# A change to a kernel

A Trainium2 kernel in raw Bass. Each change is traced through the code before it is run; then its result is given, and at the end why.

## The inputs

From the reference program:

~~~python
kernel_name = 'mk_adj_preln_d4_adj_r2_c4ac04'
~~~

The reference program's inputs, by name, type and shape:

~~~text
x: float32 [64, 128, 256]
adj: int32 [128, 128]
L0_gnn_Wq: float32 [256, 256]
L0_gnn_bq: float32 [256]
L0_gnn_Wk: float32 [256, 256]
L0_gnn_bk: float32 [256]
L0_gnn_Wv: float32 [256, 256]
L0_gnn_bv: float32 [256]
L0_gnn_Wo: float32 [256, 256]
L0_gnn_bo: float32 [256]
L1_gnn_W: float32 [256, 512]
L1_gnn_b: float32 [256]
L2_gnn_W_heads: float32 [4, 256, 256]
L2_gnn_a_heads: float32 [4, 512]
L2_gnn_W_out: float32 [1024, 256]
L2_gnn_a_out: float32 [512]
L2_gnn_w1: float32 [256, 256]
L2_gnn_b1: float32 [256]
L2_gnn_w2: float32 [256, 256]
L2_gnn_b2: float32 [256]
L2_gnn_ln_gamma: float32 [256]
L2_gnn_ln_beta: float32 [256]
L3_gnn_W: float32 [256, 128]
L3_gnn_a: float32 [2, 128, 1]
~~~

## The kernel

This version passes the check below. Parts that the changes do not touch are left out, as marked.

~~~python
import numpy as np
import concourse.bass as bass
from concourse import mybir
from contextlib import ExitStack
FP32 = mybir.dt.float32
BF16 = mybir.dt.bfloat16
F32R = mybir.dt.float32r
INT32 = mybir.dt.int32
ALU = mybir.AluOpType
ACT = mybir.ActivationFunctionType
AX = mybir.AxisListType
N = 128
D = 256
KC = D // N
G = 2
# ... lines 16 to 26 left out
    def group(self, lag):
        g = self.t - lag
        there = not isinstance(g, int) or 0 <= g < self.groups
        return there, g, (self.phase - lag) % 2
    def quarter(self, lag):
        return (self.phase - lag) % 4
def run_steps(eng, groups, step, turn=2, deepest=3, begun=-2):
    first = (max(deepest, begun - 1) + turn) // turn * turn
    for t in range(begun, first):
        step(Step(t, t % turn, groups))
    with eng.Fori(first // turn, (groups - 2) // turn) as i:
        for u in range(turn):
            step(Step(i * turn + u, u, groups))
    for t in range((groups - 2) // turn * turn, groups + deepest):
        step(Step(t, t % turn, groups))
# ... lines 42 to 49 left out
def positive(n):
    return not isinstance(n, int) or n > 0
def build_program(nc, x, adj, L0_gnn_Wq, L0_gnn_bq, L0_gnn_Wk, L0_gnn_bk, L0_gnn_Wv, L0_gnn_bv, L0_gnn_Wo,
# ... lines 53 to 55 left out
    B = x.shape[0]
    NG = B // G
# ... lines 58 to 61 left out
    with ctx:
        def sb(name, shape, dt=FP32):
            return ctx.enter_context(nc.sbuf_tensor(name, shape, dt))
        def sem(name):
            return ctx.enter_context(nc.semaphore(name))
        x_all = sb("x_all", [N, B, D])
# ... lines 68 to 78 left out
        low_rows = consts[:, N + 4:N + 5]
        head_rows = consts[:, N + 5:].rearrange("p (h n) -> p h n", h=H2)
        ident_bf = sb("ident_bf", [N, N], BF16)
# ... lines 82 to 88 stand in the diff
        edge = sb("edge", [N, N])
        deg = sb("deg", [N, 1])
        edges = sb("edges", [N, 1])
# ... lines 92 to 142 left out
        with ExitStack() as early:
# ... lines 144 to 147 left out
            wout = sb_early("wout", [N, H2 * KC, D + 2])
            prod = sb_early("prod", [N, H2 * D])
            with ExitStack() as layer0:
# ... lines 151 to 157 stand in the diff
                kT = sb_0("kT", [N, KC, G, N])
                v1 = sb_0("v1", [N, 2, G, H0, DH])
                rsumT = sb_0("rsumT", [N, KC, G, N])
# ... lines 161 to 172 stand in the diff
        wh_hi = sb("wh_hi", [N, KC, H2, D], F32R)
        wh_lo = sb("wh_lo", [N, KC, H2, D], F32R)
        wout_hi = sb("wout_hi", [N, H2 * KC, D + 2], F32R)
# ... lines 176 to 178 left out
        bank = [ctx.enter_context(nc.psum_tensor(f"bank{i}", [N, 512], FP32)) for i in range(8)]
# ... lines 180 to 199 left out
        weights_T = sem("weights_T")
        weights_dve = sem("weights_dve")
        weights_act = sem("weights_act")
        late_setup = sem("late_setup")
        out_stored = sem("out_stored")
        class Pre:
            def __init__(self, k):
# ... lines 207 to 209 left out
                self.bias = sem(f"bias{k}")
                self.x = sem(f"x_done{k}")
        pre = [Pre(k) for k in range(4)]
# ... lines 213 to 219 left out
        def pre_dve(dve, k, at):
# ... lines 221 to 226 left out
            if k == 3 or early(k, g):
                dve.wait_ge(pre[k - 1].x, g + 1)
# ... lines 229 to 231 left out
        def stats_written(dve, k, at):
            there, k, g, p = pre_group(k, at, -2)
            if there:
                dve.wait_ge(pre[k].stats, g * 2 + 1)
# ... lines 236 to 243 left out
        def pre_pool(pool, k, at):
# ... lines 245 to 249 left out
            if early(k, g):
                pool.wait_ge(pre[k - 1].h, NG + g - 1)
            elif positive(g - 1):
                pool.wait_ge(s.h, g - 1)
            nc.gpsimd.tensor_tensor(var_eps[:, p, :], mv[:, p, :, 1], eps_tile[:, :], ALU.add).then_inc(s.norm, 1)
# ... lines 255 to 257 left out
            nc.gpsimd.tensor_tensor(mean_rstd[:, p, :], mv[:, p, :, 0], rstd[:, p, :], ALU.mult).then_inc(s.norm, 1)
            pool.wait_ge(s.norm, g * 4 + 3)
            nc.gpsimd.tensor_tensor(shift[:, p, :], mean_rstd[:, p, :], minus_one[:, :], ALU.mult).then_inc(s.norm, 1)
        def pre_act(act, k, at, lag=-1):
            there, k, g, p = pre_group(k, at, lag)
            if not there:
                return
            s = pre[k]
            act.wait_ge(s.norm, g * 4 + 4)
            for c in range(G):
                last = nc.scalar.activation(h[:, p, c, :], x_all[:, bass.ds(g * G + c, 1), :].rearrange("p a d -> p (a d)"),
                                            ACT.Relu, bias=shift[:, p, c:c + 1], scale=rstd[:, p, c:c + 1])
            last.then_inc(s.h, 1)
        def x_group(g):
            return x_all[:, bass.ds(g * G, G), :]
        def bias_pool(pool, k, at, row):
# ... lines 274 to 276 left out
            pool.wait_ge(pre[k].h, g + 1)
            nc.gpsimd.tensor_tensor(x_group(g), x_group(g), row[:, :, :].broadcast_to([N, G, D]), ALU.add).then_inc(pre[k].bias, 1)
# ... lines 279 to 293 left out
        av_full = sem("av_full")
        rsum0_step = sem("rsum0_step")
        rT_full = sem("rT_full")
# ... lines 297 to 308 stand in the diff
        hT2 = sem("hT2")
        f_full = sem("f_full")
        lr_step = sem("lr_step")
# ... lines 312 to 369 left out
        for dst, src in ((degb_row, L1_gnn_b), (b2_row, L2_gnn_b2),
                         (gamma_row, L2_gnn_ln_gamma), (beta_row, L2_gnn_ln_beta)):
# ... lines 372 to 386 left out
        def _(sp):
            sp.dma_start(consts[:, 0:N + 5], shape_consts[:, 0:N + 5]).then_inc(ident_loaded, 16)
            sp.dma_start(x_group(0), x_d[:, 0:G, :]).then_inc(x_loaded[0], 16)
            for i, w in enumerate((L0_gnn_Wq, L0_gnn_Wk, L0_gnn_Wv, L0_gnn_Wo)):
                sp.dma_start(raw[:, i], w.rearrange("(c p) d -> p c d", p=N)).then_inc(w_loaded[i], 16)
            sp.dma_start(x_group(1), x_d[:, G:2 * G, :]).then_inc(x_loaded[1], 16)
            sp.dma_start(bo_row[:, 0, :], L0_gnn_bo.partition_broadcast(N)).then_inc(rows_loaded, 16)
            for p in range(2):
                sp.wait_ge(x_loaded[p], 16)
                sp.dma_start(x_group(2 + p), x_d[:, (2 + p) * G:(3 + p) * G, :]).then_inc(x_loaded[p], 16)
# ... lines 397 to 407 left out
        def _(pool):
# ... lines 409 to 422 left out
            if PHASES > 1:
                pool.wait_ge(late_setup, LATE_DONE)
                def step1(at):
# ... lines 426 to 428 left out
            if PHASES > 2:
                def step2(at):
# ... lines 431 to 433 left out
                    if there:
                        pool.wait_ge(y_step, g * 3 + 3)
                        nc.gpsimd.tensor_tensor(var_y[:, :], mv_y[:, :, 1], eps_tile[:, :], ALU.add).then_inc(y_norm, 1)
# ... lines 437 to 447 left out
        def _(dve):
# ... lines 449 to 454 left out
            def key_weights():
                dve.wait_ge(weights_T, 2)
                nc.vector.tensor_copy(wkT_hi[:, :, :], bank[5][:, :].rearrange("p (c o) -> p c o", c=2)).then_inc(weights_dve, 1)
                dve.wait_ge(weights_act, 1)
                low_weights(4, wqT_lo, wqT_hi)
            def low_weights(i, lo, hi):
                nc.vector.tensor_tensor(lo[:, :, :], bank[i][:, :].rearrange("p (c o) -> p c o", c=2), hi[:, :, :].bitcast(FP32),
                                        ALU.subtract).then_inc(weights_dve, 1)
            def other_weights():
                dve.wait_ge(weights_dve, 1)
                low_weights(5, wkT_lo, wkT_hi)
                dve.wait_ge(weights_act, 2)
# ... lines 467 to 475 left out
            def value_bias():
                dve.wait_ge(weights_T, 4)
                nc.vector.tensor_copy(woT[:, :, :], bank[7][:, :].rearrange("p (c o) -> p c o", c=2)).then_inc(weights_dve, 1)
# ... lines 479 to 485 left out
            def output_bias():
                dve.wait_ge(weights_T, 5)
# ... lines 488 to 505 left out
            def late_product(t):
# ... lines 507 to 509 left out
                if 2 * H2 <= j < 4 * H2:
                    k = slice(j % H2 * KC, (j % H2 + 1) * KC)
                    late(nc.vector.tensor_tensor(prod4, wout[:, k, 0:D], a_out_rows[:, j // H2 - 2:j // H2 - 1, :].broadcast_to([N, KC, D]), ALU.mult))
                if 4 * H2 <= j < 4 * H2 + 2:
                    s = j - 4 * H2
                    late(nc.vector.tensor_tensor(prod3, w3[:, :, 0:F3], a3_rows[:, s:s + 1, :].broadcast_to([N, KC, F3]), ALU.mult))
            def late_sum(t):
# ... lines 517 to 520 left out
                    late(nc.vector.reduce_sum(wout[:, j % H2 * KC:(j % H2 + 1) * KC, D + j // H2 - 2], prod4, AX.X))
                if 4 * H2 <= j < 4 * H2 + 2:
                    late(nc.vector.reduce_sum(w3[:, :, F3 + j - 4 * H2], prod3, AX.X))
# ... lines 524 to 535 stand in the diff
                def probs_T(r):
                    dve.wait_ge(pT0_full, gb * 4 + r + 1)
                    if positive(gb) and r == 1:
# ... lines 539 to 558 left out
                if b:
# ... lines 560 to 562 left out
                    nc.vector.reciprocal(rsum0[:, :, :], sum0[:, pb]).then_inc(rsum0_step, 1)
                moments_dve(0, at)
                if b:
                    dve.wait_ge(rsum0_step, gb * 2 + 1)
                    nc.vector.tensor_scalar(rwide0[:, :, :].rearrange("p i (r e) -> p (i r) e", e=DH),
                                            rsum0[:, :, :].rearrange("p i r -> p (i r)").unsqueeze(2).broadcast_to([N, 4 * 4, DH]),
                                            poison[:, :], None, ALU.add).then_inc(rsum0_step, 1)
                    probs_T(3)
                n, gn, _ = at.group(-1)
                if n:
                    dve.wait_ge(hT0_hi, gn + 1)
                    nc.vector.tensor_tensor(hT_lo[:, :, :, :], bank[0][:, :].rearrange("p (k c n) -> p k c n", k=KC, c=G),
                                            hT_hi[:, :, :, :].bitcast(FP32), ALU.subtract).then_inc(hT0_lo, 1)
# ... lines 576 to 584 left out
                if b:
# ... lines 586 to 589 left out
                    nc.vector.tensor_tensor(att0T[:, :, :, :], bank[2][:, :].rearrange("p (k c n) -> p k c n", k=KC, c=G),
                                            rsumT[:, :, :, :], ALU.mult).then_inc(aT_ready, 1)
                def top(r):
# ... lines 593 to 596 left out
                    nc.vector.tensor_scalar(negtop0[:, r, :], negtop0[:, r, :], float(DH) ** -0.5, None, ALU.mult).then_inc(top0_step, 1)
# ... lines 598 to 602 left out
                if b and isinstance(gb, int) and gb == NG - 1:
                    low_weights1()
                if b:
                    dve.wait_ge(o_full, gb + 1)
                    dve.wait_ge(pre[0].bias, gb + 1)
                    nc.vector.tensor_tensor(x_group(gb), bank[3][:, :].rearrange("p (c d) -> p c d", c=G), x_group(gb),
                                            ALU.add).then_inc(pre[0].x, 1)
# ... lines 610 to 643 stand in the diff
                o2, go, po = at.group(2)
                l, gl, pl = at.group(3)
                e, ge, pe_ = at.group(4)
                def elu_head(i):
                    dve.wait_ge(hd2_exp, gm * 4 + i + 1)
                    nc.vector.tensor_scalar(em[:, i % 2], em[:, i % 2], 1.0, -1.0, ALU.min, ALU.add).then_inc(hd2_elu, 1)
# ... lines 650 to 652 left out
                def low_head(i, gm):
                    dve.wait_ge(hd2_hi, gm * 4 + i + 1)
                    nc.vector.tensor_tensor(headsT_lo[:, i].rearrange("p k c n -> p k (c n)"), em[:, i % 2],
                                            headsT_hi[:, i].rearrange("p k c n -> p k (c n)").bitcast(FP32), ALU.subtract).then_inc(hd2_lo, 1)
                def soft(c):
                    dve.wait_ge(scores2, g * 2 + c + 1)
                    nc.vector.scalar_tensor_tensor(probs[:, c], probs[:, c], LEAK2, probs[:, c], ALU.mult, ALU.max).then_inc(soft2, 1)
                    dve.wait_ge(soft2, g * 4 + c * 2 + 1)
                    nc.vector.tensor_reduce(negtop2[:, c, :], probs[:, c], AX.X, ALU.max, negate=True).then_inc(soft2, 1)
                def normalise(c):
# ... lines 663 to 665 left out
                    nc.vector.tensor_tensor(probs[:, c], probs[:, c], rsum2[:, c, :].unsqueeze(2).broadcast_to([N, H2, N]),
                                            ALU.mult).then_inc(soft2n, 1)
# ... lines 668 to 672 left out
                if f:
                    dve.wait_ge(hT2_high, g + 1)
                    nc.vector.tensor_tensor(hT2_lo[:, :, :, :], bank[0][:, :].rearrange("p (k c n) -> p k c n", k=KC, c=G),
                                            hT2_hi[:, :, :, :].bitcast(FP32), ALU.subtract).then_inc(hT2, 1)
                if e:
                    dve.wait_ge(y_full, ge + 1)
                    if positive(ge):
                        dve.wait_ge(pre[2].x, ge)
                    nc.vector.tensor_tensor(y[:, :], bank[7][:, :].rearrange("p (c d) -> p c d", c=G),
                                            b2_row[:, :, :].broadcast_to([N, G, D]), ALU.add).then_inc(y_step, 1)
# ... lines 683 to 685 left out
                if f:
# ... lines 687 to 691 left out
                    nc.vector.scalar_tensor_tensor(f_part[:, :], f_high[:, :].bitcast(FP32), low_rows[0:64], bank[0][0:64, 0:N],
                                                   ALU.mult, ALU.add).then_inc(lr_step, 1)
                    dve.wait_ge(lr_step, g * 4 + 2)
                    nc.vector.tensor_scalar(left[:, :], f_part[:, :], left_mul[0:64], left_add[0:64], ALU.mult, ALU.add)
                    nc.vector.tensor_scalar(right_rows[:, :], f_part[:, :], right_mul[0:64], right_add[0:64],
                                            ALU.mult, ALU.add).then_inc(lr_step, 1)
                    dve.wait_ge(lr_step, g * 4 + 3)
                    nc.vector.tensor_tensor(right[:, :, :], right_rows[:, :].unsqueeze(1).broadcast_to([64, H2, N]),
                                            head_rows[0:64], ALU.mult).then_inc(lr_step, 1)
                    if not positive(g):
                        for half in range(2):
                            heads = slice(2 * half, 2 * half + 2)
                            dve.wait_ge(w_hi, 4 + half)
                            nc.vector.tensor_tensor(wh_lo[:, :, heads], wh[:, :, heads], wh_hi[:, :, heads].bitcast(FP32),
                                                    ALU.subtract).then_inc(w_lo, 1)
                if l:
                    dve.wait_ge(scores3, gl + 1)
                    nc.vector.scalar_tensor_tensor(t3[:, 0], t3[:, 0], LEAK2, t3[:, 0], ALU.mult, ALU.max).then_inc(top3, 1)
# ... lines 710 to 748 left out
                if l:
                    dve.wait_ge(at3_exp, gl + 1)
                    nc.vector.tensor_scalar(em3[:, :, :, :], em3[:, :, :, :], 1.0, -1.0, ALU.min, ALU.add).then_inc(at3_elu, 1)
# ... lines 752 to 759 left out
                    nc.vector.tensor_tensor(outT_lo[:, :, :, :], outT[:, :, :, :], outT_hi[:, :, :, :].bitcast(FP32),
                                            ALU.subtract).then_inc(outT_ready, 1)
# ... lines 762 to 771 left out
                if l:
# ... lines 773 to 775 left out
                    nc.vector.tensor_tensor(uT_lo[:, :, :, :], uT[:, :, :, :], uT_hi[:, :, :, :].bitcast(FP32),
                                            ALU.subtract).then_inc(u_ready, 1)
                if e:
# ... lines 779 to 785 left out
                    dve.wait_ge(pre[2].bias, ge + 1)
                    for c in range(G):
                        xs = x_all[:, bass.ds(ge * G + c, 1), :].rearrange("p a d -> p (a d)")
                        last = nc.vector.scalar_tensor_tensor(xs, y[:, c, :], rstd_y[:, c:c + 1], xs, ALU.mult, ALU.add)
                    last.then_inc(pre[2].x, 1)
# ... lines 791 to 793 left out
                if isinstance(at.t, int) and at.t == 0:
                    dve.wait_ge(w_hi, 6)
                    nc.vector.tensor_tensor(flat(wout_lo), flat(wout), flat(wout_hi).bitcast(FP32), ALU.subtract).then_inc(w_lo, 1)
            def step3(at):
                n, gn, _ = at.group(-1)
# ... lines 799 to 802 left out
                if e:
                    dve.wait_ge(at4_full, ge + 1)
                    if positive(ge):
                        dve.wait_ge(pre[3].x, ge)
                    nc.vector.reciprocal(rsum4_c[:, :], sum4[:, pe_, :]).then_inc(rsum4, 1)
                if m:
                    dve.wait_ge(h3_ready, gm + 1)
                    xs = x_all[:, bass.ds(gm * G, G), F3:D]
                    nc.vector.tensor_tensor(xs, xs, h3[:, at.quarter(1), :, 0:F3], ALU.add)
                stats_written(dve, 3, at)
                if e:
                    dve.wait_ge(rsum4, ge + 1)
                    for c in range(G):
                        xs = x_all[:, bass.ds(ge * G + c, 1), 0:F3].rearrange("p a d -> p (a d)")
                        last = nc.vector.scalar_tensor_tensor(xs, bank[4][:, c * F3:(c + 1) * F3], rsum4_c[:, c:c + 1], xs, ALU.mult, ALU.add)
                    last.then_inc(pre[3].x, 1)
                moments_dve(3, at)
                if m:
                    dve.wait_ge(scores4, gm + 1)
                    nc.vector.scalar_tensor_tensor(t4[:, pm], t4[:, pm], LEAK3, t4[:, pm], ALU.mult, ALU.max).then_inc(soft4, 1)
                    dve.wait_ge(soft4, gm * 3 + 1)
                    nc.vector.tensor_tensor(t4[:, pm], t4[:, pm], neg3[:, :].unsqueeze(1).broadcast_to([N, G, N]), ALU.add).then_inc(soft4, 1)
# ... lines 825 to 827 left out
                if n:
                    dve.wait_ge(hT3_full, gn + 1)
                    if positive(gn):
                        dve.wait_ge(w3_full, gn)
                    nc.vector.tensor_copy(hT[:, :, :, :], bank[0][:, :].rearrange("p (k c n) -> p k c n", k=KC, c=G)).then_inc(hT3, 1)
            run_steps(dve, NG, step2, deepest=4, begun=0)
            run_steps(dve, NG, step3, 4, begun=LAST_BEGUN)
        @block.scalar
# ... lines 836 to 845 stand in the diff
                def probs_T(r):
                    act.wait_ge(pT0_full, gb * 4 + r + 1)
                    if positive(gb) and r == 0:
                        act.wait_ge(av_full, gb)
                    nc.scalar.copy(probsT[:, r], bank[2][:, :].rearrange("p (k n) -> p k n", k=4)).then_inc(pT0_act, 1)
                def exp(r, g, p):
# ... lines 852 to 854 left out
                    for i in range(4):
                        last = nc.scalar.activation(probs[:, r, i, :], bank[4 + r][:, i * N:(i + 1) * N], ACT.Exp,
                                                    bias=negtop0[:, r, i:i + 1], scale=float(DH) ** -0.5,
# ... lines 858 to 873 left out
                n, gn, _ = at.group(-1)
                if f:
# ... lines 876 to 878 left out
                    nc.scalar.copy(v1[:, p, :, :, :].rearrange("p c h e -> p (c h e)"), bank[1][:, :]).then_inc(v_ready, 1)
                if b:
                    probs_T(2)
                if n:
                    if not positive(gn):
                        high_weights(2, wvT_hi)
                    act.wait_ge(hT0_full, gn + 1)
                    if positive(gn):
                        act.wait_ge(v_full, gn)
                    nc.scalar.copy(hT_hi[:, :, :, :], bank[0][:, :].rearrange("p (k c n) -> p k c n", k=KC, c=G)).then_inc(hT0_hi, 1)
                if b:
# ... lines 890 to 892 left out
                    nc.scalar.copy(rsumT[:, :, :, :], bank[3][:, :].rearrange("p (k c n) -> p k c n", k=KC, c=G)).then_inc(rT_ready, 1)
                if isinstance(at.t, int) and at.t == NG:
                    high_weights1()
                ahead, ga, _ = at.group(-2)
                if ahead and positive(ga - 1) or isinstance(ga, int) and NG <= ga < NG + 2:
                    act.wait_ge(hT0_full, ga - 1)
                pre_act(act, 0, at, -2)
# ... lines 900 to 902 left out
            def high_weights(i, dst):
                act.wait_ge(weights_T, i + 1)
                nc.scalar.copy(dst[:, :, :], bank[4 + i][:, :].rearrange("p (c o) -> p c o", c=2)).then_inc(weights_act, 1)
            act.dma_start(adj_i[:, :], adj).then_inc(adj_loaded, 16)
            for dst, src in ((bq_c, L0_gnn_bq), (bk_c, L0_gnn_bk), (bv_c, L0_gnn_bv), (b1_c, L2_gnn_b1)):
                act.dma_start(dst[:, :], src).then_inc(rows_loaded, 16)
            act.wait_ge(pool_setup, 1)
            nc.scalar.copy(warm[:, :], pow_half[:, :])
# ... lines 911 to 935 stand in the diff
                o2, go, po = at.group(2)
                l, gl, pl = at.group(3)
                def project_out(j):
                    act.wait_ge(whs_full, g * 4 + j + 1)
                    nc.scalar.copy(whs[:, p, j // 2, j % 2 * 2 * D:(j % 2 + 1) * 2 * D], bank[1 + j % 2][:, :]).then_inc(whs_ready, 1)
# ... lines 941 to 946 left out
                def high_head(i, gm):
# ... lines 948 to 950 left out
                    nc.scalar.copy(headsT_hi[:, i].rearrange("p k c n -> p k (c n)"), em[:, i % 2]).then_inc(hd2_hi, 1)
# ... lines 952 to 963 left out
                def probs_T(c):
# ... lines 965 to 967 left out
                    nc.scalar.copy(probsT[:, c], bank[3 + c][:, :].rearrange("p (h n) -> p h n", h=H2)).then_inc(pT2_ready, 1)
                if f:
                    act.wait_ge(hT2_full, g + 1)
                    nc.scalar.copy(hT2_hi[:, :, :, :], bank[0][:, :].rearrange("p (k c n) -> p k c n", k=KC, c=G)).then_inc(hT2_high, 1)
                    if not positive(g):
                        act.wait_ge(o1_full, NG)
                        for half in range(2):
                            heads = slice(2 * half, 2 * half + 2)
                            nc.scalar.copy(wh_hi[:, :, heads], wh[:, :, heads]).then_inc(w_hi, 1)
# ... lines 977 to 983 left out
                if l:
# ... lines 985 to 989 left out
                    for c in range(G):
                        last = nc.scalar.activation(t3[:, 0, c, :], bank[7][:, c * N:(c + 1) * N], ACT.Identity,
                                                    bias=wh2[:, pl, c, D:D + 1])
# ... lines 993 to 1012 left out
                if l:
# ... lines 1014 to 1016 left out
                    nc.scalar.copy(p3T[:, :, :], bank[7][:, 0:G * N].rearrange("p (c n) -> p c n", c=G)).then_inc(pT3_ready, 1)
# ... lines 1018 to 1035 left out
                n, gn, _ = at.group(-1)
                if n and positive(gn - 1):
                    act.wait_ge(hT2_full, gn - 1)
# ... lines 1039 to 1054 left out
                if isinstance(at.t, int) and at.t == 0:
                    nc.scalar.copy(flat(wout_hi), flat(wout)).then_inc(w_hi, 1)
                if o2:
# ... lines 1058 to 1060 left out
                    nc.scalar.copy(wh2[:, po, 0, :], bank[5][:, 0:D + 2]).then_inc(wh2_act, 1)
                last_stage_step(at, 6, step3)
            def step3(at):
# ... lines 1064 to 1066 left out
                if m:
# ... lines 1068 to 1070 left out
                    for c in range(G):
                        last = nc.scalar.activation(t4[:, pm, c, :], bank[2][:, c * N:(c + 1) * N], ACT.Identity,
                                                    bias=h3[:, at.quarter(1), c, F3:F3 + 1])
                    last.then_inc(scores4, 1)
                if l:
# ... lines 1076 to 1078 left out
                    nc.scalar.copy(p4T[:, :, :], bank[3][:, 0:G * N].rearrange("p (c n) -> p c n", c=G)).then_inc(pT4_ready, 1)
                if f:
# ... lines 1081 to 1083 left out
                    nc.scalar.copy(h3[:, at.quarter(0)], bank[1][:, 0:G * (F3 + 2)].rearrange("p (c d) -> p c d", c=G)).then_inc(h3_ready, 1)
                n, gn, _ = at.group(-1)
                if n and positive(gn - 1):
                    act.wait_ge(hT3_full, gn - 1)
# ... lines 1088 to 1099 left out
        def _(pe):
            pe.wait_ge(ident_loaded, 16)
            for i in range(4):
# ... lines 1103 to 1106 left out
                last.then_inc(weights_T, 1)
            def value_bias():
                pe.wait_ge(dve_setup, BV_DONE)
                pe.wait_ge(weights_dve, 5)
                for k in range(KC):
                    last = nc.tensor.matmul(bank[2][:, 0:D], bv_wide[:, k, :], woT[:, k, :], start=(k == 0), stop=(k == KC - 1))
                last.then_inc(weights_T, 1)
            def transpose_group(dst, src):
                for k in range(KC):
                    for c in range(G):
                        last = nc.tensor.transpose(dst[:, (k * G + c) * N:(k * G + c + 1) * N], src[:, c, k * N:(k + 1) * N], ident)
                return last
            def neighbours(dst, column, stop):
                for c in range(G):
                    last = nc.tensor.matmul(dst[:, c * N:(c + 1) * N], column[:, c, :].broadcast_to([N, N]), ident, is_transpose=True,
                                            start=c == 0 or stop, stop=stop)
                return last
# ... lines 1124 to 1133 stand in the diff
                f, g, p = at.group(0)
                b, gb, pb = at.group(1)
                def project_T(dst, w_hi, w_lo):
                    for o in range(KC):
                        for k in range(KC):
                            for w, src in ((w_hi, hT_hi), (w_lo, hT_hi), (w_hi, hT_lo)):
                                last = nc.tensor.matmul(dst[:, o * G * N:(o + 1) * G * N], w[:, k, o * N:(o + 1) * N],
                                                        src[:, k].rearrange("p c n -> p (c n)"),
                                                        start=(k == 0 and w is w_hi and src is hT_hi), stop=(k == KC - 1 and src is hT_lo))
# ... lines 1143 to 1149 left out
                def probs_T(r):
# ... lines 1151 to 1153 left out
                    if positive(gb) and r == 1:
                        pe.wait_ge(pre[0].x, gb)
# ... lines 1156 to 1162 left out
                if f:
# ... lines 1164 to 1166 left out
                    if not positive(g):
                        pe.wait_ge(weights_act, 1)
# ... lines 1169 to 1176 left out
                if f:
                    pe.wait_ge(q_ready, g + 1)
                    if not positive(g):
                        pe.wait_ge(weights_act, 2)
# ... lines 1181 to 1186 left out
                n, gn, pn = at.group(-1)
                if n:
                    pe.wait_ge(pre[0].h, gn + 1)
                    if positive(gn):
                        pe.wait_ge(k_ready, gn)
                    transpose_group(bank[0], h[:, pn]).then_inc(hT0_full, 1)
# ... lines 1193 to 1230 left out
                if b:
                    pe.wait_ge(aT_ready, gb + 1)
                    for c in range(G):
                        for k in range(KC):
                            last = nc.tensor.matmul(bank[3][:, c * D:(c + 1) * D], att0T[:, k, c, :], woT[:, k, :],
                                                    start=(k == 0), stop=(k == KC - 1))
# ... lines 1237 to 1275 stand in the diff
                o2, go, po = at.group(2)
                l, gl, pl = at.group(3)
                e, ge, pe_ = at.group(4)
                def features():
                    first = True
                    for c in range(G):
                        cols = slice((1 - c) * DH, (3 - c) * DH)
                        for k in range(KC):
                            for w, src in ((wf_hi, hT2_hi), (wf_lo, hT2_hi), (wf_hi, hT2_lo)):
                                last = nc.tensor.matmul(bank[0][0:2 * DH, 0:N], w[:, k, cols], src[:, k, c, :], start=first,
                                                        stop=(c == G - 1 and k == KC - 1 and src is hT2_lo))
# ... lines 1287 to 1332 left out
                def second_ffn():
                    pe.wait_ge(u_ready, ge * 2 + 2)
                    for c in range(G):
                        for k in range(KC):
                            for src, w in ((uT_hi, ffn2_hi), (uT_hi, ffn2_lo), (uT_lo, ffn2_hi)):
                                last = nc.tensor.matmul(bank[7][:, c * D:(c + 1) * D], src[:, k, c, :], w[:, k, :], start=False,
                                                        stop=(c == G - 1 and k == KC - 1 and src is uT_lo))
                    last.then_inc(y_full, 1)
                def scores():
# ... lines 1342 to 1347 stand in the diff
                        rows = slice(c * 32, (c + 1) * 32)
                        nc.tensor.matmul(bank[1 + c][:, :], left[rows, :], right[rows].rearrange("p h n -> p (h n)"),
                                         start=False, stop=True).then_inc(s2_full, 1)
# ... lines 1351 to 1369 left out
                def first_ffn():
                    pe.wait_ge(outT_ready, gl * 2 + 2)
                    for o in range(KC):
                        for k in range(KC):
                            for w, src in ((ffn1_hi, outT_hi), (ffn1_lo, outT_hi), (ffn1_hi, outT_lo)):
                                last = nc.tensor.matmul(bank[7][:, o * G * N:(o + 1) * G * N], w[:, k, o * N:(o + 1) * N],
                                                        src[:, k].rearrange("p c n -> p (c n)"),
                                                        start=(k == 0 and w is ffn1_hi and src is outT_hi), stop=(k == KC - 1 and src is outT_lo))
                    last.then_inc(u_full, 1)
                if f:
                    pe.wait_ge(pre[2].h, g + 1)
# ... lines 1381 to 1388 stand in the diff
                        if positive(gm):
                            pe.wait_ge(hd2_elu, gm * 8 - 2 + 2 * c)
# ... lines 1391 to 1438 left out
            def step3(at):
                n, gn, pn = at.group(-1)
# ... lines 1441 to 1464 left out
                if l:
                    pe.wait_ge(pT4_ready, gl + 1)
                    if positive(gl):
                        pe.wait_ge(pre[3].x, gl)
# ... lines 1469 to 1471 left out
                if n:
                    pe.wait_ge(pre[3].h, gn + 1)
                    if positive(gn):
                        pe.wait_ge(hT3, gn)
# ... lines 1476 to 1506 left out
~~~

## The check

Each version is built for the chip and then run in the instruction-level simulator with its race detector on. The run must end, and the outputs must be finite and agree with the reference within bounds. A version can fail by a data race, a semaphore race, a deadlock, NaN or inf, wrong values, a read of memory that it has not written, or a refusal by the build. The simulator fills memory that was never written with NaN and refuses most reads of bytes that still belong to an earlier tile.

## Change 1, to the kernel above

~~~diff
--- before.py
+++ after.py
@@ -82,7 +82,7 @@
         ones = sb("ones", [N, N])
         adj_i = sb("adj_i", [N, N], INT32)
         adj_f = sb("adj_f", [N, N])
-        adjT = sb("adjT", [N, N])
+        adjT_hi, adjT_lo = [sb(name, [N, N], F32R) for name in ("adjT_hi", "adjT_lo")]
         hide0 = sb("hide0", [N, 4, N], BF16)
         hide2 = sb("hide2", [N, 4, N], BF16)
         neg3 = sb("neg3", [N, N])
@@ -151,7 +151,6 @@
                 sb_0 = taker(layer0)
                 wqT_hi, wqT_lo, wkT_hi, wkT_lo, wvT_hi, wvT_lo = [
                     sb_0(f"w{w}T_{part}", [N, KC, D], F32R) for w in "qkv" for part in ("hi", "lo")]
-                woT = sb_0("woT", [N, KC, D])
                 hT_hi = sb_0("hT_hi", [N, KC, G, N], F32R)
                 hT_lo = sb_0("hT_lo", [N, KC, G, N], F32R)
                 qT = sb_0("qT", [N, KC, G, N])
@@ -161,12 +160,13 @@
                 att0T = sb_0("att0T", [N, KC, G, N])
                 rwide0 = sb_0("rwide0", [N, 4, 4 * DH])
                 bv_wide = sb_0("bv_wide", [N, KC, N])
+                woT = sb_0("woT", [N, KC, D])
             with ExitStack() as layer1:
                 sb_1 = taker(layer1)
-                w1T_hi = sb_1("w1T_hi", [N, 2 * KC, D], F32R)
-                w1T_lo = sb_1("w1T_lo", [N, 2 * KC, D], F32R)
-                hd = sb_1("hd", [N, 2, G, D])
-                hdT_hi, hdT_lo, ahT_hi, ahT_lo = [sb_1(name, [N, 2, KC, G, N], F32R) for name in ("hdT_hi", "hdT_lo", "ahT_hi", "ahT_lo")]
+                w1T_hi = sb_1("w1T_hi", [N, KC, 2 * D], F32R)
+                w1T_lo = sb_1("w1T_lo", [N, KC, 2 * D], F32R)
+                hT1_hi, hT1_lo = [sb_1(name, [N, 2, KC, G, N], F32R) for name in ("hT1_hi", "hT1_lo")]
+                mj_hi, mj_lo = [sb_1(name, [N, 2, G, D], F32R) for name in ("mj_hi", "mj_lo")]
         whs = sb("whs", [N, 2, G, H2 * D])
         headsT_hi = sb("headsT_hi", [N, H2, KC, G, N], F32R)
         headsT_lo = sb("headsT_lo", [N, H2, KC, G, N], F32R)
@@ -297,12 +297,14 @@
         rT_ready = sem("rT_ready")
         aT_ready = sem("aT_ready")
         o_full = sem("o_full")
-        hd_ready = sem("hd_ready")
-        hdT_full = sem("hdT_full")
+        hT1_full = sem("hT1_full")
+        hT1_high = sem("hT1_high")
+        hT1_low = sem("hT1_low")
         w1_lo = sem("w1_lo")
-        hdT_ready = [sem("hdT_hi_ready"), sem("hdT_lo_ready")]
-        ahT_full = sem("ahT_full")
-        ahT_ready = [sem("ahT_hi_ready"), sem("ahT_lo_ready")]
+        m1_full = sem("m1_full")
+        mj_high = sem("mj_high")
+        mj_low = sem("mj_low")
+        mi_added = sem("mi_added")
         o1_full = sem("o1_full")
         hT2_full = sem("hT2_full")
         hT2_high = sem("hT2_high")
@@ -524,12 +526,11 @@
                 if j == 4 * H2 + 2:
                     late(nc.vector.tensor_copy(wh_f[:, :, 2 * H2:4 * H2], wh_f[:, :, 0:2 * H2]))
             def low_weights1():
-                for i in range(2):
-                    dve.wait_ge(weights_act, 4 + i)
-                    nc.vector.tensor_tensor(w1T_lo[:, i * 2:i * 2 + 2, :], bank[4 + i][:, :].rearrange("p (c o) -> p c o", c=2),
-                                            w1T_hi[:, i * 2:i * 2 + 2, :].bitcast(FP32), ALU.subtract).then_inc(w1_lo, 1)
-                dve.wait_ge(pre[1].h, 1)
-                nc.vector.tensor_scalar(hd[:, 0], h[:, 0], deg[:, :], None, ALU.mult).then_inc(hd_ready, 1)
+                dve.wait_ge(weights_act, 3)
+                nc.vector.tensor_tensor(adjT_lo[:, :], bank[6][:, 0:N], adjT_hi[:, :].bitcast(FP32), ALU.subtract).then_inc(w1_lo, 1)
+                for k in range(KC):
+                    dve.wait_ge(weights_act, 4 + k)
+                    nc.vector.tensor_tensor(w1T_lo[:, k, :], bank[4 + k][:, :], w1T_hi[:, k, :].bitcast(FP32), ALU.subtract).then_inc(w1_lo, 1)
             def step0(at):
                 f, g, p = at.group(0)
                 b, gb, pb = at.group(1)
@@ -610,34 +611,44 @@
             run_steps(dve, NG, step0, deepest=LATE_FIRST + 4 * H2 + 3)
             assert late_count[0] == LATE_DONE
             def step1(at):
+                n, gn, pn = at.group(-1)
+                b, gb, pb = at.group(1)
+                z, gz, pz = at.group(2)
                 pre_dve(dve, 1, at)
-                f, g, p = at.group(0)
-                b, gb, pb = at.group(1)
                 stats_written(dve, 1, at)
-                if f:
-                    for ready, hi, lo, b0 in ((hdT_ready, hdT_hi, hdT_lo, 0), (ahT_ready, ahT_hi, ahT_lo, 2)):
-                        dve.wait_ge(ready[0], g + 1)
-                        nc.vector.tensor_tensor(lo[:, p], bank[b0 + p][:, :].rearrange("p (k c n) -> p k c n", k=KC, c=G),
-                                                hi[:, p].bitcast(FP32), ALU.subtract).then_inc(ready[1], 1)
+                if z:
+                    dve.wait_ge(o1_full, gz + 1)
+                    dve.wait_ge(mi_added, gz + 1)
+                    nc.vector.tensor_tensor(x_group(gz), bank[2 + pz][:, :].rearrange("p (c d) -> p c d", c=G), x_group(gz),
+                                            ALU.add).then_inc(pre[1].x, 1)
                 moments_dve(1, at)
-                n, gn, pn = at.group(-1)
                 if n:
-                    dve.wait_ge(pre[1].h, gn + 1)
+                    dve.wait_ge(hT1_high, gn + 1)
                     if positive(gn - 1):
-                        dve.wait_ge(hdT_full, gn - 1)
-                    nc.vector.tensor_scalar(hd[:, pn], h[:, pn], deg[:, :], None, ALU.mult).then_inc(hd_ready, 1)
+                        dve.wait_ge(m1_full, gn - 1)
+                    nc.vector.tensor_tensor(hT1_lo[:, pn], bank[pn][:, :].rearrange("p (k c n) -> p k c n", k=KC, c=G),
+                                            hT1_hi[:, pn].bitcast(FP32), ALU.subtract).then_inc(hT1_low, 1)
+                if b:
+                    dve.wait_ge(mj_high, gb + 1)
+                    if positive(gb - 1):
+                        dve.wait_ge(o1_full, gb - 1)
+                    for c in range(G):
+                        last = nc.vector.tensor_tensor(mj_lo[:, pb, c, :], bank[4 + 2 * pb + c][:, D:2 * D], mj_hi[:, pb, c, :].bitcast(FP32),
+                                                       ALU.subtract)
+                    last.then_inc(mj_low, 1)
+                if b:
+                    dve.wait_ge(pre[1].bias, gb + 1)
+                    for c in range(G):
+                        xs = x_all[:, bass.ds(gb * G + c, 1), :].rearrange("p a d -> p (a d)")
+                        last = nc.vector.scalar_tensor_tensor(xs, bank[4 + 2 * pb + c][:, 0:D], deg[:, :], xs, ALU.mult, ALU.add)
+                    last.then_inc(mi_added, 1)
                 if isinstance(at.t, int) and 1 <= at.t <= 3:
                     lo, w, hi = ((wf_lo[:, :, DH:2 * DH], wh_f[:, :, :], wf_hi[:, :, DH:2 * DH]), (flat(ffn1_lo), flat(ffn1), flat(ffn1_hi)),
                                  (flat(ffn2_lo), flat(ffn2), flat(ffn2_hi)))[at.t - 1]
                     dve.wait_ge(w_hi, at.t)
                     nc.vector.tensor_tensor(lo, w, hi.bitcast(FP32), ALU.subtract).then_inc(w_lo, 1)
-                if b:
-                    dve.wait_ge(o1_full, gb + 1)
-                    dve.wait_ge(pre[1].bias, gb + 1)
-                    nc.vector.tensor_tensor(x_group(gb), bank[4 + pb][:, :].rearrange("p (c d) -> p c d", c=G), x_group(gb),
-                                            ALU.add).then_inc(pre[1].x, 1)
             if PHASES > 1:
-                run_steps(dve, NG, step1, begun=0)
+                run_steps(dve, NG, step1, begun=-1)
             def step2(at):
                 f, g, p = at.group(0)
                 m, gm, pm = at.group(1)
@@ -836,10 +847,10 @@
         def _(act):
             def high_weights1():
                 act.wait_ge(weights_T, 6)
-                nc.scalar.copy(adjT[:, :], bank[6][:, 0:N]).then_inc(weights_act, 1)
-                for i in range(2):
-                    act.wait_ge(weights_T, 7 + i)
-                    nc.scalar.copy(w1T_hi[:, i * 2:i * 2 + 2, :], bank[4 + i][:, :].rearrange("p (c o) -> p c o", c=2)).then_inc(weights_act, 1)
+                nc.scalar.copy(adjT_hi[:, :], bank[6][:, 0:N]).then_inc(weights_act, 1)
+                for k in range(KC):
+                    act.wait_ge(weights_T, 7 + k)
+                    nc.scalar.copy(w1T_hi[:, k, :], bank[4 + k][:, :]).then_inc(weights_act, 1)
             def step0(at):
                 f, g, p = at.group(0)
                 b, gb, pb = at.group(1)
@@ -911,25 +922,31 @@
             high_weights(0, wqT_hi)
             run_steps(act, NG, step0)
             def step1(at):
-                f, g, p = at.group(0)
-                if f:
-                    act.wait_ge(hdT_full, g + 1)
-                    if positive(g - 1):
-                        act.wait_ge(o1_full, g - 1)
-                    nc.scalar.copy(hdT_hi[:, p], bank[p][:, :].rearrange("p (k c n) -> p k c n", k=KC, c=G)).then_inc(hdT_ready[0], 1)
-                    act.wait_ge(ahT_full, g + 1)
-                    nc.scalar.copy(ahT_hi[:, p], bank[2 + p][:, :].rearrange("p (k c n) -> p k c n", k=KC, c=G)).then_inc(ahT_ready[0], 1)
-                n, gn, _ = at.group(-1)
-                if n and positive(gn - 1) or isinstance(gn, int) and NG <= gn < NG + 2:
-                    act.wait_ge(ahT_full, gn - 1)
-                pre_act(act, 1, at)
+                n, gn, pn = at.group(-1)
+                b, gb, pb = at.group(1)
+                if n:
+                    act.wait_ge(hT1_full, gn + 1)
+                    if positive(gn - 1):
+                        act.wait_ge(m1_full, gn - 1)
+                    nc.scalar.copy(hT1_hi[:, pn], bank[pn][:, :].rearrange("p (k c n) -> p k c n", k=KC, c=G)).then_inc(hT1_high, 1)
+                if b:
+                    act.wait_ge(m1_full, gb + 1)
+                    if positive(gb - 1):
+                        act.wait_ge(o1_full, gb - 1)
+                    for c in range(G):
+                        last = nc.scalar.copy(mj_hi[:, pb, c, :], bank[4 + 2 * pb + c][:, D:2 * D])
+                    last.then_inc(mj_high, 1)
+                ahead, ga, _ = at.group(-2)
+                if ahead and positive(ga - 1) or isinstance(ga, int) and NG <= ga < NG + 2:
+                    act.wait_ge(hT1_full, ga - 1)
+                pre_act(act, 1, at, -2)
                 if isinstance(at.t, int) and 1 <= at.t <= 3:
                     if at.t == 1:
                         act.wait_ge(late_setup, LATE_DONE)
                     hi, w = ((wf_hi[:, :, DH:2 * DH], wh_f[:, :, :]), (flat(ffn1_hi), flat(ffn1)), (flat(ffn2_hi), flat(ffn2)))[at.t - 1]
                     nc.scalar.copy(hi, w).then_inc(w_hi, 1)
             if PHASES > 1:
-                run_steps(act, NG, step1, begun=0)
+                run_steps(act, NG, step1, begun=-1)
             def step2(at):
                 f, g, p = at.group(0)
                 m, gm, pm = at.group(1)
@@ -1124,10 +1141,10 @@
             def transpose_weights1():
                 pe.wait_ge(later_loads_done, LATER_LOADED)
                 nc.tensor.transpose(bank[6][:, 0:N], adj_f[:, :], ident).then_inc(weights_T, 1)
-                for i in range(2):
-                    for k in range(KC):
+                for k in range(KC):
+                    for i in range(2):
                         for c in range(KC):
-                            last = nc.tensor.transpose(bank[4 + i][:, (k * KC + c) * N:(k * KC + c + 1) * N],
+                            last = nc.tensor.transpose(bank[4 + k][:, (i * KC + c) * N:(i * KC + c + 1) * N],
                                                        raw1[:, c, (i * KC + k) * N:(i * KC + k + 1) * N], ident)
                     last.then_inc(weights_T, 1)
             def step0(at):
@@ -1237,39 +1254,39 @@
                     last.then_inc(o_full, 1)
             run_steps(pe, NG, step0)
             def step1(at):
+                n, gn, pn = at.group(-1)
                 f, g, p = at.group(0)
                 b, gb, pb = at.group(1)
-                if f:
-                    pe.wait_ge(hd_ready, g + 1)
+                if n:
+                    pe.wait_ge(pre[1].h, gn + 1)
+                    if positive(gn - 1):
+                        pe.wait_ge(hT1_low, gn - 1)
+                    transpose_group(bank[pn], h[:, pn]).then_inc(hT1_full, 1)
+                if f:
+                    pe.wait_ge(hT1_low, g + 1)
                     if positive(g - 1):
-                        pe.wait_ge(hdT_ready[1], g - 1)
-                    transpose_group(bank[p], hd[:, p]).then_inc(hdT_full, 1)
-                    if isinstance(g, int) and g == 1:
-                        pe.wait_ge(pre[0].x, NG)
-                    if positive(g - 1):
-                        pe.wait_ge(ahT_ready[1], g - 1)
-                    for k in range(KC):
-                        for c in range(G):
-                            last = nc.tensor.matmul(bank[2 + p][:, (k * G + c) * N:(k * G + c + 1) * N], h[:, p, c, k * N:(k + 1) * N],
-                                                    adjT[:, :], start=True, stop=True)
-                    last.then_inc(ahT_full, 1)
+                        pe.wait_ge(mj_low, g - 1)
+                        pe.wait_ge(mi_added, g - 1)
+                    for c in range(G):
+                        for k in range(KC):
+                            for src, w in ((hT1_hi, w1T_hi), (hT1_hi, w1T_lo), (hT1_lo, w1T_hi)):
+                                last = nc.tensor.matmul(bank[4 + 2 * p + c][:, :], src[:, p, k, c, :], w[:, k, :],
+                                                        start=(k == 0 and src is hT1_hi and w is w1T_hi), stop=(k == KC - 1 and src is hT1_lo))
+                    last.then_inc(m1_full, 1)
                 if b:
-                    pe.wait_ge(hdT_ready[1], gb + 1)
-                    pe.wait_ge(ahT_ready[1], gb + 1)
+                    pe.wait_ge(mj_low, gb + 1)
                     if positive(gb - 1):
                         pe.wait_ge(pre[1].x, gb - 1)
-                    for c in range(G):
-                        for k in range(2 * KC):
-                            src_hi, src_lo = (src[:, pb, k % KC, c, :] for src in ((hdT_hi, hdT_lo) if k < KC else (ahT_hi, ahT_lo)))
-                            o = bank[4 + pb][:, c * D:(c + 1) * D]
-                            nc.tensor.matmul(o, src_hi, w1T_hi[:, k, :], start=(k == 0), stop=False)
-                            nc.tensor.matmul(o, src_hi, w1T_lo[:, k, :], start=False, stop=False)
-                            last = nc.tensor.matmul(o, src_lo, w1T_hi[:, k, :], start=False, stop=(k == 2 * KC - 1))
+                    if isinstance(gb, int) and gb == 1:
+                        pe.wait_ge(pre[0].x, NG)
+                    for a, m in ((adjT_hi, mj_hi), (adjT_hi, mj_lo), (adjT_lo, mj_hi)):
+                        last = nc.tensor.matmul(bank[2 + pb][:, :], a[:, :], m[:, pb].rearrange("p c d -> p (c d)"),
+                                                start=(a is adjT_hi and m is mj_hi), stop=(a is adjT_lo))
                     last.then_inc(o1_full, 1)
             if PHASES > 1:
                 pe.wait_ge(weights_act, 5)
-                pe.wait_ge(w1_lo, 2)
-                run_steps(pe, NG, step1, begun=0)
+                pe.wait_ge(w1_lo, 3)
+                run_steps(pe, NG, step1, begun=-1)
             def step2(at):
                 f, g, p = at.group(0)
                 m, gm, pm = at.group(1)
@@ -1342,6 +1359,8 @@
                     pe.wait_ge(lr_step, g * 4 + 4)
                     if positive(g):
                         pe.wait_ge(whs_ready, g * 4)
+                    if not positive(g):
+                        pe.wait_ge(pre[1].x, NG)
                     for c in range(G):
                         nc.tensor.matmul(bank[1 + c][:, :], ident_bf[:, :], hide2[:, :, :], start=True, stop=False)
                     for c in range(G):
@@ -1381,8 +1400,6 @@
                     if positive(g):
                         pe.wait_ge(lr_step, g * 4)
                     transpose_group(bank[0], h[:, p]).then_inc(hT2_full, 1)
-                if m and isinstance(gm, int) and gm == 0:
-                    pe.wait_ge(pre[1].x, NG)
                 if m:
                     for c in range(G):
                         pe.wait_ge(soft2n, gm * 4 + c * 2 + 2)
~~~

### Trace

1. Hunks in order.
 - `adjT` becomes F32R `adjT_hi`, `adjT_lo`.
 - `woT` moves to the end of layer0; layer1 now holds `w1T_hi/lo`, `hT1_hi/lo`, `mj_hi/lo`.
 - Eight semaphores replace eight.
 - DVE `low_weights1` adds `adjT_lo` (bank 6) and indexes by `k`.
 - DVE `step1` has lags -1, 1, 2 and uses banks 0/1, 4..7, 2/3.
 - ACT `high_weights1` and `step1` are rewritten, with pre_act at lag -2.
 - PE `transpose_weights1` is reordered and `step1` is transpose, product, adjacency product.
 - The `pre[1].x` wait in `step2` moves from `m` into `scores`.

2. Algebra. The old code formed [deg·h, A·h] times the weight; the new one forms mi and mj, then deg·mi + A·mj. The transpose puts `raw1[:, c, (i*KC+k)*N...]` at bank 4+k, column (i*2+c)*128. So i=0 fills 0:256 (mi, the half that met `hd`) and i=1 fills 256:512 (mj). `last.then_inc` sits in the `k` loop, so weights_T reaches 7 and 8. For the adjacency, lhsT `adjT[j,i]` with rhs `mj[j,:]` gives sum over j of adjT[j,i]·mj[j], the same contraction as before. `deg[:, :]` is per node, and the mi rows are nodes. Values agree.

3. Operands. Each m1 matmul is 128x128 by 128x512 into one whole bank, 2048 bytes, which the Trainium skill's PSUM page allows. The adjacency product also has 512 columns. All operands of both are F32R. Start is true once per bank and group, on the first term only; each bank holds one group, so no clearing hits another. The STT reads one PSUM tensor and one SBUF tensor, which is legal.

4. Setup counts. `high_weights(0)` and `(2)` give weights_act 1 and 2; adjT_hi gives 3, w1T_hi 4 and 5. DVE waits 3, then 4+k, and w1_lo reaches 3; PE waits 5 and 3. Could ACT and DVE meet on one bank? DVE enters bank 6, 4 or 5 only after ACT's increment for that bank. No meeting.

5. Layer1 aliasing in bytes. With DH=32, layer0 is: six weights 0..12288, hT_hi to 14336, hT_lo to 16384, qT to 18432, kT to 20480, v1 to 24576. Layer1 is: w1T_hi 0..4096 and w1T_lo to 8192 (as before), hT1_hi to 12288, hT1_lo to 16384, mj_hi to 20480, mj_lo to 24576. Does hT1_hi overwrite wvT while PE reads it? ACT writes after `hT1_full`, incremented by a PE instruction after every layer 0 matmul, and matmuls complete in program order. hT1_lo waits hT1_high, mj_hi waits m1_full, mj_lo waits mj_high: each chains to PE. The layer1 total of 24576 bytes is below layer0's; the outside growth is 512 bytes.

6. First trips of step1.
 - t=-1: phase 1, gn=0, pn=0. PE waits pre[1].h 1 and transposes to bank 0; ACT copies on hT1_full 1; DVE subtracts on hT1_high 1.
 - t=0: gn=1 in bank 1; f g=0 waits hT1_low 1 and writes banks 4,5.
 - t=1: g=1 writes banks 6,7; ACT copies mj for gb=0 on m1_full 1; DVE makes mj_lo, adds mi after `pre[1].bias` 1; PE writes bank 2.
 - t=2: gb=1 waits pre[0].x NG before bank 3; DVE z gz=0 waits o1_full 1 and mi_added 1.
 Bank 2's last layer 0 reader fed aT_ready NG, already waited by PE.

7. Middle trip t=6, slot reuse. PE n gn=7 waits hT1_low 6, so group 5's reader of bank 1 is done. f g=6 waits mj_low 5 and mi_added 5, so group 4 has left banks 4,5; ACT's read precedes mj_low through mj_high. o1 gb=5 waits pre[1].x 4, group 3, bank 3. hT1_hi gn=7 waits m1_full 6; PE waited hT1_low for group 5 first, so DVE's read of the old hT1_hi is covered. mj_hi gb=5 waits o1_full 4, which follows mj_low 4. All closed.

8. The h slots. ACT writes group ga=8 into slot 0 after hT1_full 7, covering group 6's transpose. DVE no longer reads h, so that count suffices. At t=NG-2, ga=NG waits NG-1, the same form as layer 0 at lag -2. Does begun=-1 repeat group 1 of layer 1? `pre_group` is left out; the old ACT step at t=0 with lag -1 also named group 1 after layer 0 had supplied groups 0 and 1, so it has to drop that group. The function's own lines are not printed.

9. Deadlock. In step t ACT's hT1 copy needs PE n, which needs pre[1].h t+2, given by ACT in step t-1. ACT b needs m1_full t from PE step t-1, fed by DVE step t-2. ACT pre_act for t+2 needs DVE statistics issued at the head of DVE step t. DVE z needs PE step t-1, fed by DVE step t-1. DVE's bias wait needs Pool, whose norms depend on earlier ACT h and on DVE work issued before that wait. Pool's early rule needs pre[1].h NG-1 at layer 2 group 0, given at t=NG-4. No cycle.

10. Order on x. Pool's bias follows pre[1].h; mi follows bias; z waits mi_added, which closes the same-engine read-after-write that the skill's VectorE page warns DRAIN does not protect. Layer 2's early statistics (groups 0 and 1) wait pre[1].x. The tail runs to t=NG+2, so b ends at NG and z at NG+1.

11. Boundary to step2. Bank 0 was released by hT1_low NG. The scores write banks 1 and 2; bank 2 was read by z, hence the new `pre[1].x` NG wait for g=0. It covers mi_added too, so banks 3..7 are free before t=1, where `m` begins. Of the printed PE writes at t=0 before it, transposes and features use bank 0. The unprinted ones are not guessed. `wh_hi` waits o1_full NG, which follows every read of layer1 buffers; wh_lo follows w_hi.

12. Nothing found fails. The riskiest access is step2's first score write to bank 2 against z's read, closed by `pe.wait_ge(pre[1].x, NG)`. Residual doubt lies in unprinted `pre_group` and Pool lines. Forecast: the version should pass.

Verdict before the run: it passes the check (chance of passing: 85 in 100).

### Result

The version passed the check.

## Why change 1 passed

A near version failed with a data race:

~~~text
PsumBankConflict: PSUM bank conflict (core 0): Activation READ(bank4) and the earlier DVE READ(bank4) both use PSUM bank 4, partitions 0-31, and nothing orders them: the earlier instruction is DVE instruction #754 and engine Activation is only synchronized with DVE instructions through #750.
[cut]
~~~

From that version to this one:

~~~diff
--- before.py
+++ after.py
@@ -617,11 +617,9 @@
                 pre_dve(dve, 1, at)
                 stats_written(dve, 1, at)
-                if b:
-                    dve.wait_ge(m1_full, gb + 1)
-                    dve.wait_ge(pre[1].bias, gb + 1)
-                    for c in range(G):
-                        xs = x_all[:, bass.ds(gb * G + c, 1), :].rearrange("p a d -> p (a d)")
-                        last = nc.vector.scalar_tensor_tensor(xs, bank[4 + 2 * pb + c][:, 0:D], deg[:, :], xs, ALU.mult, ALU.add)
-                    last.then_inc(mi_added, 1)
+                if z:
+                    dve.wait_ge(o1_full, gz + 1)
+                    dve.wait_ge(mi_added, gz + 1)
+                    nc.vector.tensor_tensor(x_group(gz), bank[2 + pz][:, :].rearrange("p (c d) -> p c d", c=G), x_group(gz),
+                                            ALU.add).then_inc(pre[1].x, 1)
                 moments_dve(1, at)
                 if n:
@@ -639,9 +637,10 @@
                                                        ALU.subtract)
                     last.then_inc(mj_low, 1)
-                if z:
-                    dve.wait_ge(o1_full, gz + 1)
-                    dve.wait_ge(mi_added, gz + 1)
-                    nc.vector.tensor_tensor(x_group(gz), bank[2 + pz][:, :].rearrange("p (c d) -> p c d", c=G), x_group(gz),
-                                            ALU.add).then_inc(pre[1].x, 1)
+                if b:
+                    dve.wait_ge(pre[1].bias, gb + 1)
+                    for c in range(G):
+                        xs = x_all[:, bass.ds(gb * G + c, 1), :].rearrange("p a d -> p (a d)")
+                        last = nc.vector.scalar_tensor_tensor(xs, bank[4 + 2 * pb + c][:, 0:D], deg[:, :], xs, ALU.mult, ALU.add)
+                    last.then_inc(mi_added, 1)
                 if isinstance(at.t, int) and 1 <= at.t <= 3:
                     lo, w, hi = ((wf_lo[:, :, DH:2 * DH], wh_f[:, :, :], wf_hi[:, :, DH:2 * DH]), (flat(ffn1_lo), flat(ffn1), flat(ffn1_hi)),
~~~

The easiest place to break is banks 4 to 7 after `m1_full`. Activation copies columns `D:2 * D` of each bank into `mj_hi`, while DVE must read columns `0:D` of the same bank for the mi sum. Disjoint columns do not help. The Trainium skill's PSUM page forbids two engines in one bank and quadrant at once, reads against reads included, and the message enforces the same rule.

Here the mi block stands behind the `mj_lo` block on DVE's queue. That block opens with `dve.wait_ge(mj_high, gb + 1)`, and `mj_high` rises on Activation's last copy, so every DVE read of the pair of banks follows both copies. Before PE rewrites the pair, it waits for `mj_low` and `mi_added`.

The near version put the mi block at the head of the step, behind only `dve.wait_ge(m1_full, gb + 1)` and the bias wait. `m1_full` also releases Activation's copy, and the Pool bias depends on `pre[1].h`, not on that copy. DVE READ(bank4) and Activation READ(bank4) were therefore unordered. Instruction #754 is likely the `scalar_tensor_tensor` with `c` = 0, and the Activation read likely the `mj_hi` copy. On a chip such reads can raise PSUM_COLLISION and return wrong data (not run).

The trace in hindsight. The forecast was right, but the deciding read pair was only half closed. Step 7 has "ACT's read precedes mj_low through mj_high", which orders `mj_lo` and PE's reuse. No step sets the mi read of columns `0:D` against Activation's copy; step 10 says only "mi follows bias". Step 12 names the bank 2 score write as riskiest, a different access.

Step 1 is false in "Eight semaphores replace eight": seven are removed and seven added, with `w1_lo` kept.

Steps 8 and 9 lean on the left-out `pre_group` and Pool lines, and step 11 leaves unprinted PE writes open. The pass settles those doubts for the simulator only.

To carry over. When a change makes one matmul bank feed two reading engines, check that one reader waits on the other's completion semaphore; a shared wait on the producer leaves them unordered, even at disjoint columns.
